# A change to a kernel

A Trainium2 kernel in raw Bass. Each change is traced through the code before it is run; then its result is given, and at the end why.

## The inputs

From the reference program:

~~~python
kernel_name = 'mk_conv_attn_hybrid_d2_conv_nchw256_r4_436eb7'
~~~

The reference program's inputs, by name, type and shape:

~~~text
x: float32 [16, 64, 16, 16]
L0_conv_W1: float32 [64, 64]
L0_conv_b1: float32 [64]
L0_conv_Wl: float32 [9, 256, 128]
L0_conv_bl: float32 [9, 128]
L0_conv_Wr: float32 [9, 256, 128]
L0_conv_Wf: float32 [128, 256]
L0_conv_bf: float32 [256]
L0_conv_W2: float32 [64, 64]
L0_conv_b2: float32 [64]
L1_attn_W_in: float32 [64, 256]
L1_attn_b_in: float32 [256]
L1_attn_W_conv: float32 [128, 128]
L1_attn_b_conv: float32 [128]
L1_attn_A_log: float32 [128, 16]
L1_attn_W_bc: float32 [128, 32]
L1_attn_b_bc: float32 [32]
L1_attn_W_dt: float32 [128, 128]
L1_attn_b_dt: float32 [128]
L1_attn_W_out: float32 [128, 64]
L1_attn_b_out: float32 [64]
L1_ffn_Wr: float32 [64, 8]
L1_ffn_br: float32 [8]
L1_ffn_ln_g: float32 [8, 64]
L1_ffn_ln_b: float32 [8, 64]
L1_ffn_W1: float32 [8, 64, 256]
L1_ffn_b1: float32 [8, 256]
L1_ffn_W2: float32 [8, 256, 64]
L1_ffn_b2: float32 [8, 64]
~~~

## The kernel

This version passes the check below. Parts that the changes do not touch are left out, as marked.

~~~python
import concourse.bass as bass
from concourse import mybir
from contextlib import ExitStack
B, D, HW = 16, 64, 256
HALF = B // 2
G = HALF
T = 2 * HW
HID, NODES, NE = 128, 64, 9
NODE = {"A": (0, 32), "B": (32, 48), "C": (48, 64)}
EDGES = [("A", "B"), ("B", "A"), ("A", "C"), ("C", "A"), ("B", "C"), ("C", "B"), ("A", "A"), ("B", "B"), ("C", "C")]
INNER, ST = 128, 16
BLK = INNER // ST
NBLK = INNER // BLK
SLOTS = NBLK // 2
CHUNKS = 4
BY_PE = (12, 13, 14, 15)
EXP_ORDER = (0, 1, 2, 3, 4, 5, 6, 7, 8, 9, 10, 12, 13, 11, 14, 15)
EXP, FH = 8, 256
KC = FH // 128
NROWS = EXP * KC + NE + 2 + 1 + 1 + 1 + EXP + 1 + EXP + EXP
EPS = 1e-5
R, _at = {}, 0
for _name, _n in (("b1", EXP * KC), ("bl", NE), ("b_in", 2), ("b_conv", 1), ("b_dt", 1),
                  ("b_out", 1), ("b2", EXP), ("cb2", 1), ("ln_g", EXP), ("ln_b", EXP)):
    R[_name] = _at
    _at += _n
assert _at == NROWS
SEMS = """ld_x0 ld_x1 ld_rows ld_wgn ld_wr ld_wl ld_wf ld_wssm ld_ffn ld_dup
pdt pu k_sel0 b0
gn_stat gn_agg gn_avg gn_dev gn_dsq gn_var gn_ln gn_rs gn_out
k_zero k_ident k_sel k_misc k_selu k_seld k_selw k_mask k_cw1 bbx bbcol
ht_mm ht_ev mu_ready wrs_ready o_mm c_mm bls_ready c_ev r_add r_ready out_mm out_ev y_mm res_ready
prep1 cols_ev wmt_ev a_exp a_neg a_selx prep2 wz bz b1c wbr ffn_g ffn_h ffn_l
cen1 sq1 var1 ln1 rs1 xn1 z_mm g_mm xc sg
dtz_mm b_mm c_rep_mm sp_abs sp_exp sp_ln sp_relu cs dt u dt_out u_out dt_in0 dt_in1 dt_in2 dt_pe u_in0 u_in1 u_in2 u_in3 col0 aexp
bm scan cm ysum
yg po t1 cen2 sq2 var2 ln2 rs2 lnq rq tn xn2 xh2 xl2
lg lgb m1 dd ex s1 ms1 o1 e2 m2 s2 s2r ms2 o2 den rden num wt wn vhi vlo wtr wtc wb_mm wb
f1 gl f2 me acc out_sem""".split()
def rep(ap, axis, n):
    v = ap.unsqueeze(axis)
    return v.broadcast_to([*v.shape[:axis], n, *v.shape[axis + 1:]])
def build(nc, x, cW1, cb1, Wl, bl, Wr, Wf, bf, cW2, cb2, W_in, b_in, W_conv, b_conv, A_log, W_bc, b_bc,
          W_dt, b_dt, W_out, b_out, fWr, fbr, ln_g, ln_b, W1, b1, W2, b2, out):
    fp32, f32r = mybir.dt.float32, mybir.dt.float32r
    ALU = mybir.AluOpType
    ACT = mybir.ActivationFunctionType
    AX = mybir.AxisListType.X
    dt_dram = nc.dram_tensor("dt_scratch", (2, BLK, NBLK, T), fp32, kind="Internal").ap()
    u_dram = nc.dram_tensor("u_scratch", (2, BLK, NBLK, T), fp32, kind="Internal").ap()
    ctx = ExitStack()
    with ctx:
        def sb(name, shape, dt=fp32):
            return ctx.enter_context(nc.sbuf_tensor(name, shape, dt))
        S = {n: ctx.enter_context(nc.semaphore(n)) for n in SEMS}
        def since(eng, name, count):
            if count <= 0:
                return
            eng.wait_ge(S[name], count)
        def so_far(g, ahead):
            return min(g + ahead, G)
# ... lines 62 to 88 left out
        bbcol = sb("bbcol", [128, 2])
# ... lines 90 to 109 left out
        xnt = sb("xnt", [128, HW])
        xc = sb("xc", [128, 2, T])
        sg = sb("sg", [128, 3, T])
        sp = sb("sp", [128, T])
        rl = sb("rl", [128, T])
        u = rl
        dts = sb("dts", [128, 2, T])
        Cs = sb("Cs", [128, 2, T])
        av = sb("av", [128, NBLK, T])
        ub = sb("ub", [128, NBLK, T])
        RING = 8
        hs = sb("hs", [128, RING, 2, T])
        ygs = sb("ygs", [128, T])
        t1 = sb("t1s", [128, 2, HW])
        sq2 = sb("sq2s", [128, HW])
        rs2 = sb("rs2s", [128, HW])
        rqs = sb("rqs", [128, HW])
        tns = sb("tns", [128, HW])
        xnt2 = sb("xnt2", [64, T])
        X2 = sb("X2", [128, T], f32r)
        rt = sb("rt", [128, 12, 4, EXP])
        rv = sb("rv", [128, 8, 4])
        vv = sb("vv", [128, 2, 2, 2, EXP])
        wT = sb("wT", [32, HW], f32r)
        wbs = sb("wbs", [128, EXP, HW])
        hb = sb("hb", [128, 4, T])
        mes = sb("mes", [128, 4, HW])
        acc = sb("accs", [128, 2, HW])
        def within(buf, at, shape):
            n = 1
            for d in shape:
                n *= d
            names = "abcd"[:len(shape)]
            view = buf[:, at:at + n]
            if len(shape) > 1:
                view = view.rearrange("p (" + " ".join(names) + ") -> p " + " ".join(names), **dict(zip(names[1:], shape[1:])))
            return view, at + n
        gn = hs[:, :, :, :].rearrange("p a b t -> p (a b t)")[:, 0:HALF * HW].rearrange("p (b f) -> p b f", b=HALF)
        buf0 = av[:, :, :].rearrange("p m t -> p (m t)")
        buf1 = ub[:, :, :].rearrange("p m t -> p (m t)")
        sel0 = hs[:, RING - 1, :, :].rearrange("p a t -> p (a t)")[:, 0:4 * 128].rearrange("p (m n) -> p m n", m=4)
        B0 = hs[:, RING - 2, 0, :]
        W1g = wbs[:, :, :]
        W1r = hb[:, :, :].rearrange("p r t -> p (r t)").rearrange("p (e f) -> p e f", e=EXP)
        Wrs_raw, at = within(buf0, 0, [NE, 2, HID])
        Wls, at = within(buf0, at, [NE, 2, HID])
        hT, at = within(buf0, at, [2, B, NODES])
        Wrsum, at = within(buf1, 0, [3, 2, HID])
        rT, at = within(buf1, at, [B, NODES])
        selWf, at = within(buf1[0:32], at, [EXP, 2, 64])
        Wfs, at = within(buf1, at, [HW])
        bfs, at = within(buf1, at, [HW])
        Wcv, at = within(buf1, at, [INNER])
        Asel, at = within(buf1, at, [ST, BLK])
        cb1s, at = within(buf1, at, [NODES])
        cW1bd, at = within(buf1, at, [2 * NODES])
        rows, at = within(buf1[0:NROWS], at, [128])
        assert at <= NBLK * T
        P = ctx.enter_context(nc.psum_tensor("P", [128, 8, 512], fp32))
        BB = 2
        XD, XA, XB, XC, YS = 3, 4, 5, 6, 7
        v = nc.vector
        a_ = nc.scalar
        pe = nc.tensor
        gp = nc.gpsimd
        def node_edges(t):
            return [i for i, (_, d) in enumerate(EDGES) if d == t]
# ... lines 177 to 179 left out
        def step_out(eng, g, p):
            eng.wait_ge(S["dt"], g + 1)
            eng.dma_start(dt_dram[p].rearrange("e j t -> j e t"), dts[:, p, :]).then_inc(S["dt_out"], 16)
            eng.wait_ge(S["u"], g + 1)
            eng.dma_start(u_dram[p].rearrange("e j t -> j e t"), u[:, :]).then_inc(S["u_out"], 16)
        def loads(c, g):
            return 16 * (g if c == 0 else g + 1)
        def sp_spread(sp_, g, p):
# ... lines 188 to 193 left out
            for c in range(CHUNKS):
# ... lines 195 to 199 left out
                if 4 * c not in BY_PE:
                    sp_.dma_start(av[:, 4 * c:4 * c + 4, :], rep(dt_dram[p][:, 4 * c:4 * c + 4, :], 0, ST)).then_inc(S[f"dt_in{c}"], 16)
                if c == (g == 0):
                    sp_.wait_ge(S["u_out"], 16 * (g + 1))
                sp_.dma_start(ub[:, 4 * c:4 * c + 4, :], rep(u_dram[p][:, 4 * c:4 * c + 4, :], 0, ST)).then_inc(S[f"u_in{c}"], 16)
        def sp_out(sp_, g, p):
            sp_.wait_ge(S["acc"], EXP * (g + 1))
            for h in range(2):
                sp_.dma_start(ov[h, :, g:g + 1, :], acc[64 * h:64 * h + 64, p:p + 1, :]).then_inc(S["out_sem"], 16)
        @block.sync
        def _(sp_):
# ... lines 211 to 215 left out
            for h in range(2):
                sp_.dma_start(cW1bd[64 * h:64 * h + 64, NODES * h:NODES * h + NODES], cW1).then_inc(S["ld_wgn"], 16)
            sp_.dma_start(cb1s[:, :], rep(cb1, 0, 128)).then_inc(S["ld_wgn"], 16)
            for fh in range(2):
                sp_.dma_start(Wrs_raw[:, :, fh, :], Wr[:, 128 * fh:128 * fh + 128, :].rearrange("i f n -> f i n")).then_inc(S["ld_wr"], 16)
            for fh in range(2):
                sp_.dma_start(Wls[:, :, fh, :], Wl[:, 128 * fh:128 * fh + 128, :].rearrange("i f n -> f i n")).then_inc(S["ld_wl"], 16)
            sp_.dma_start(Wfs[:, :], Wf).then_inc(S["ld_wf"], 16)
            sp_.dma_start(bfs[:, :], rep(bf, 0, 128)).then_inc(S["ld_wf"], 16)
            def row(name, ap, off=0):
                sp_.dma_start(rows[R[name] + off:R[name] + off + ap.shape[0], 0:ap.shape[-1]], ap).then_inc(S["ld_rows"], 16)
# ... lines 227 to 244 left out
            for h in range(2):
                sp_.dma_start(Wrt[64 * h:64 * h + 64, h, :], fWr).then_inc(S["ld_dup"], 16)
            sp_.dma_start(brs[:, :], rep(fbr, 0, 128)).then_inc(S["ld_dup"], 16)
            for g in range(2):
                sp_spread(sp_, g, g % 2)
# ... lines 250 to 255 left out
        def step_input(eng, by, g, p):
            eng.wait_ge(S["sp_ln"], g + 1)
            eng.wait_ge(S["sp_relu"], g + 1)
            since(eng, "dt_out", 16 * (g - 1))
            since(eng, "dt_pe", len(BY_PE) * (g - 1))
            by.tensor_tensor(dts[:, p, :], rl[:, :], sp[:, :], ALU.add).then_inc(S["dt"], 1)
            eng.wait_ge(S["dt"], g + 1)
            by.tensor_tensor(u[:, :], dts[:, p, :], xc[:, p, :], ALU.mult).then_inc(S["u"], 1)
        def pool_restart(eng, g, c):
            if 4 * c not in BY_PE:
                since(eng, f"dt_in{c}", loads(c, g))
            gp.memset(av[:, 4 * c:4 * c + 4, :].rearrange("p m (h f) -> p m h f", h=2)[:, :, :, 0:1], 0.0).then_inc(S["col0"], 1)
        def pool_slot(eng, g, p, n):
            eng.wait_ge(S["scan"], SLOTS * g + n + 1)
            if n == 0:
                eng.wait_ge(S["cs"], g + 1)
            at = (SLOTS * g + n) % RING
            gp.tensor_tensor(hs[:, at, :, :], hs[:, at, :, :],
                             rep(Cs[:, p, :], 1, 2), ALU.mult).then_inc(S["cm"], 1)
        def pool_acc(eng, g, p, e):
            eng.wait_ge(S["me"], EXP * g + e + 1)
            if e == 0:
                since(eng, "out_sem", 32 * g)
                prev = t1[:, p, :]
            else:
                eng.wait_ge(S["acc"], EXP * g + e)
                prev = acc[:, p, :]
            gp.tensor_tensor(acc[:, p, :], prev, mes[:, e % 4, :], ALU.add).then_inc(S["acc"], 1)
        def pool_x2(eng, g):
            eng.wait_ge(S["xh2"], g + 1)
            eng.wait_ge(S["cm"], min(SLOTS * (g + 1) + 2, SLOTS * G))
            since(eng, "acc", EXP * g)
            gp.tensor_tensor(X2[64:128, :], xnt2[:, :], X2[0:64, :], ALU.subtract).then_inc(S["xl2"], 1)
        def pool_router(eng, g):
            eng.wait_ge(S["xl2"], g + 1)
            eng.wait_ge(S["o2"], g + 1)
            gp.tensor_tensor(rt[:, 9], rt[:, 8], rep(rv[:, 2], 2, EXP), ALU.mult).then_inc(S["num"], 1)
            eng.wait_ge(S["num"], g + 1)
            gp.tensor_tensor(rt[:, 10], rt[:, 9], rt[:, 4], ALU.add).then_inc(S["wt"], 1)
            eng.wait_ge(S["wt"], g + 1)
            eng.wait_ge(S["rden"], g + 1)
            gp.tensor_tensor(rt[:, 11], rt[:, 10], rep(rv[:, 5], 2, EXP), ALU.mult).then_inc(S["wn"], 1)
            eng.wait_ge(S["wn"], g + 1)
            w4 = rt[:, 11].rearrange("p (q h) e -> p q h e", h=2)
            since(eng, "wtr", 2 * g)
            gp.tensor_copy(vv[:, :, :, 0, :].bitcast(f32r), w4).then_inc(S["vhi"], 1)
            eng.wait_ge(S["vhi"], g + 1)
            gp.tensor_tensor(vv[:, :, :, 1, :], w4, vv[:, :, :, 0, :], ALU.subtract).then_inc(S["vlo"], 1)
        @block.gpsimd
        def _(eng):
# ... lines 306 to 343 left out
            for k, m in enumerate(BY_PE):
                gp.tensor_copy(selD[:, k, :].rearrange("p (s e) -> p s e", e=BLK),
                               rep(ident[:, BLK * m:BLK * m + BLK], 1, ST)).then_inc(S["k_seld"], 1)
            for m in range(4):
                gp.tensor_copy(sel0[:, m, :].rearrange("p (s e) -> p s e", e=BLK),
                               rep(ident[:, BLK * m:BLK * m + BLK], 1, ST)).then_inc(S["k_sel0"], 1)
            eng.wait_ge(S["ld_wr"], 32)
            for ti, t in enumerate("ABC"):
                e0, e1, e2 = node_edges(t)
                gp.tensor_tensor(Wrsum[:, ti], Wrs_raw[:, e0], Wrs_raw[:, e1], ALU.add).then_inc(S["wrs_ready"], 1)
            eng.wait_ge(S["wrs_ready"], 3)
            for ti, t in enumerate("ABC"):
                gp.tensor_tensor(Wrsum[:, ti], Wrsum[:, ti], Wrs_raw[:, node_edges(t)[2]], ALU.add).then_inc(S["wrs_ready"], 1)
            eng.wait_ge(S["ld_ffn"], 32)
            eng.wait_ge(S["cols_ev"], 1)
            gp.tensor_tensor(W1g[:, :, :], W1r[:, :, :], rep(cols[:, R["ln_g"]:R["ln_g"] + EXP], 2, FH),
                             ALU.mult).then_inc(S["ffn_g"], 1)
            eng.wait_ge(S["ffn_h"], 1)
            gp.tensor_tensor(W1L[:, :, :], W1g[:, :, :], W1H[:, :, :], ALU.subtract).then_inc(S["ffn_l"], 1)
# ... lines 363 to 365 left out
            def body(i, p, nxt, nxt2, prev):
                q = 1 - p
                def weighted(lo):
                    if prev is not None:
                        for e in range(lo, lo + 2):
                            pool_acc(eng, prev, q, e)
                pool_slot(eng, i, p, 0)
                if i == 0:
                    pool_restart(eng, 0, 1)
                if nxt is not None:
                    step_input(eng, gp, nxt, q)
                if i > 0:
                    pool_restart(eng, i, 2)
                pool_slot(eng, i, p, 1)
                if prev is not None:
                    pool_x2(eng, prev)
                    pool_router(eng, prev)
                pool_slot(eng, i, p, 2)
                if i == 0:
                    pool_restart(eng, 0, 2)
                pool_slot(eng, i, p, 3)
                pool_slot(eng, i, p, 4)
                weighted(0)
                pool_slot(eng, i, p, 5)
                weighted(2)
                pool_slot(eng, i, p, 6)
                if nxt is not None and i > 0:
                    pool_restart(eng, nxt, 0)
                    pool_restart(eng, nxt, 1)
                weighted(4)
                pool_slot(eng, i, p, 7)
                if nxt is not None and i == 0:
                    pool_restart(eng, nxt, 0)
                    pool_restart(eng, nxt, 1)
                weighted(6)
# ... lines 401 to 406 left out
        def act_lnA1(eng, g, bank=XD):
            eng.wait_ge(S["cen1"], g + 1)
            since(eng, "var1", g)
            a_.activation(sq[:, :], P[:, bank, 0:HW], ACT.Square).then_inc(S["sq1"], 1)
        def act_lnA2(eng, g, bank=XD):
            eng.wait_ge(S["var1"], g + 1)
            since(eng, "xn1", g)
            a_.activation(rs[:, :], P[:, bank, HW:T], ACT.Ln, bias=epst[:, 0:1]).then_inc(S["ln1"], 1)
            eng.wait_ge(S["ln1"], g + 1)
            a_.activation(rs[:, :], rs[:, :], ACT.Exp, scale=-0.5).then_inc(S["rs1"], 1)
        def act_siluz(eng, g):
            eng.wait_ge(S["z_mm"], g + 1)
            since(eng, "c_rep_mm", g - 1)
            since(eng, "b_mm", g - 1)
            since(eng, "u", g - 1)
            a_.activation(xc[:, g % 2, :], P[:, XA, :], ACT.Silu, bias=bz[:, 0:1]).then_inc(S["xc"], 1)
        def act_silug(eng, g):
            eng.wait_ge(S["g_mm"], g + 1)
            since(eng, "yg", g - 2)
            a_.activation(sg[:, g % 3, :], P[:, XC, :], ACT.Silu, bias=cols[:, R["b_in"] + 1:R["b_in"] + 2]).then_inc(S["sg"], 1)
        def act_abs(eng, g):
            eng.wait_ge(S["dtz_mm"], g + 1)
            since(eng, "dt", g)
            a_.activation(sp[:, :], P[:, XA, :], ACT.Abs, bias=cols[:, R["b_dt"]:R["b_dt"] + 1]).then_inc(S["sp_abs"], 1)
        def act_softplus(eng, g):
            eng.wait_ge(S["sp_abs"], g + 1)
            a_.activation(sp[:, :], sp[:, :], ACT.Exp, scale=-1.0).then_inc(S["sp_exp"], 1)
            eng.wait_ge(S["sp_exp"], g + 1)
            a_.activation(sp[:, :], sp[:, :], ACT.Ln, bias=onet[:, 0:1]).then_inc(S["sp_ln"], 1)
        def act_c(eng, g, p):
            eng.wait_ge(S["c_rep_mm"], g + 1)
            since(eng, "cm", SLOTS * (g - 1))
            a_.activation(Cs[:, p, :], P[:, XC, :], ACT.Identity, bias=bbcol[:, 1:2]).then_inc(S["cs"], 1)
        def act_decay(eng, g, *blocks):
            for m in blocks:
                steps = av[:, m, :].rearrange("p (h f) -> p h f", h=2)[:, :, 1:HW]
                if m in BY_PE:
                    eng.wait_ge(S["dt_pe"], len(BY_PE) * g + BY_PE.index(m) + 1)
                    since(eng, "scan", SLOTS * (g - 1) + m // 2 + 1)
                    dt_of = P[:, (YS, XA)[m % 2], :].rearrange("p (h f) -> p h f", h=2)[:, :, 1:HW]
                elif g == 0 and m < 4:
                    eng.wait_ge(S["pdt"], m + 1)
                    dt_of = P[:, (YS, XB)[m % 2], :].rearrange("p (h f) -> p h f", h=2)[:, :, 1:HW]
                else:
                    if m % 4 == 0:
                        eng.wait_ge(S[f"dt_in{m // 4}"], loads(m // 4, g))
                    dt_of = steps
                a_.activation(steps, dt_of, ACT.Exp, scale=Aneg[:, m:m + 1]).then_inc(S["aexp"], 1)
        def act_lnF1(eng, g):
            eng.wait_ge(S["cen2"], g + 1)
            since(eng, "var2", g)
            a_.activation(sq2[:, :], P[:, XB, 0:HW], ACT.Square).then_inc(S["sq2"], 1)
        def act_lnF2(eng, g):
            eng.wait_ge(S["var2"], g + 1)
            since(eng, "tn", g)
            a_.activation(rs2[:, :], P[:, XB, HW:T], ACT.Ln, bias=epst[:, 0:1]).then_inc(S["ln2"], 1)
            since(eng, "xn2", 2 * g)
            a_.activation(rqs[:, :], P[:, XB, HW:T], ACT.Ln, scale=1.0 + EPS, bias=eps2t[:, 0:1]).then_inc(S["lnq"], 1)
            eng.wait_ge(S["ln2"], g + 1)
            a_.activation(rs2[:, :], rs2[:, :], ACT.Exp, scale=-0.5).then_inc(S["rs2"], 1)
            eng.wait_ge(S["lnq"], g + 1)
            a_.activation(rqs[:, :], rqs[:, :], ACT.Exp, scale=-0.5).then_inc(S["rq"], 1)
        def act_router(eng, g):
            eng.wait_ge(S["dd"], g + 1)
            a_.activation(rt[:, 2], rt[:, 1], ACT.Exp).then_inc(S["ex"], 1)
        def act_wt(eng, g):
            eng.wait_ge(S["wtr"], 2 * (g + 1))
            since(eng, "wb_mm", EXP * g)
            a_.activation(wT[:, :], P[0:32, XD, 0:HW], ACT.Copy).then_inc(S["wtc"], 1)
        def act_wb(eng, g, r):
            eng.wait_ge(S["wb_mm"], EXP * g + 2 * r + 2)
            if r == 0:
                since(eng, "me", EXP * g)
            a_.activation(wbs[:, 2 * r:2 * r + 2, :].rearrange("p e f -> p (e f)"), P[:, YS, :], ACT.Copy).then_inc(S["wb"], 1)
        def act_gelu(eng, g, p):
            for r in (2 * p, 2 * p + 1):
                eng.wait_ge(S["f1"], EXP * KC * g + r + 1)
                since(eng, "f2", EXP * KC * g + max(r - 3, 0))
                a_.activation(hb[:, r % 4, :], P[:, (XA, XB)[r % 2], :], ACT.Gelu, bias=b1c[:, r:r + 1]).then_inc(S["gl"], 1)
        @block.scalar
        def _(eng):
            for ap, src, sem in ((Wcv[:, :], W_conv, "ld_wssm"), (Als[:, :], A_log, "ld_wssm"), (Wins[0:64, :], W_in, "ld_wssm"),
                                 (Wins[64:128, :], W_in, "ld_wssm"), (Wbcs[:, :], W_bc, "ld_wssm"), (Wdts[:, :], W_dt, "ld_wssm"),
                                 *((Wouts[32 * q:32 * q + 32, :], W_out.rearrange("(c q e) n -> q c e n", c=4, q=4)[q], "ld_wssm") for q in range(4))):
                eng.dma_start(ap, src).then_inc(S[sem], 16)
            a_.preload_act_table_set("natural_log_exp_and_others")
            eng.wait_ge(S["k_misc"], 4)
            eng.wait_ge(S["gn_var"], 1)
            a_.activation(gvar[:, :], P[:, 0, 2 * HALF:3 * HALF], ACT.Ln, bias=epst[:, 0:1]).then_inc(S["gn_ln"], 1)
            eng.wait_ge(S["gn_ln"], 1)
            a_.activation(grs[:, :], gvar[:, :], ACT.Exp, scale=-0.5).then_inc(S["gn_rs"], 1)
            eng.wait_ge(S["prep1"], 4)
            eng.wait_ge(S["wmt_ev"], 2)
            a_.activation(Aexp[:, :], P[:, 7, 192:192 + NBLK], ACT.Exp).then_inc(S["a_exp"], 1)
            eng.wait_ge(S["ffn_g"], 1)
            a_.activation(W1H[:, :, :], W1g[:, :, :], ACT.Copy).then_inc(S["ffn_h"], 1)
            eng.wait_ge(S["r_add"], 3)
            for b in (0, HALF // 2):
                part = rT[:, :, :].rearrange("p (h b) n -> p h b n", h=2)[:, :, b:b + HALF // 2, :]
                a_.activation(part, part, ACT.Relu, scale=1.0 / 3.0).then_inc(S["r_ready"], 1)
            def body(i, p, nxt, nxt2, prev):
                q = 1 - p
                act_decay(eng, i, 4, 5, 6, 7)
                if i == 0:
                    step_out(eng, 1, 1)
                act_decay(eng, i, 8, 9)
                if prev is not None:
                    act_lnF1(eng, prev)
                act_decay(eng, i, 10)
                if prev is not None:
                    act_lnF2(eng, prev)
                if nxt is not None:
                    act_c(eng, nxt, q)
                act_decay(eng, i, 12)
                if nxt2 is not None:
                    act_lnA1(eng, nxt2)
                act_decay(eng, i, 13, 11)
                if nxt2 is not None:
                    act_lnA2(eng, nxt2)
                if prev is not None:
                    act_router(eng, prev)
                act_decay(eng, i, 14, 15)
                if prev is not None:
                    a_.preload_act_table_set("gelu_and_others")
                    for n in range(EXP):
                        act_gelu(eng, prev, n)
                        if n == 0:
                            act_wt(eng, prev)
                        if n in range(1, 5):
                            act_wb(eng, prev, n - 1)
                if nxt2 is not None:
                    a_.preload_act_table_set("silu_and_others")
                    act_siluz(eng, nxt2)
                    act_silug(eng, nxt2)
                a_.preload_act_table_set("natural_log_exp_and_others")
                if nxt is not None:
                    act_decay(eng, nxt, 0, 1)
                if nxt2 is not None:
                    act_abs(eng, nxt2)
                    act_softplus(eng, nxt2)
                if nxt is not None:
                    act_decay(eng, nxt, 2, 3)
            act_lnA1(eng, 0, XA)
            act_lnA2(eng, 0, XA)
            a_.preload_act_table_set("silu_and_others")
            act_siluz(eng, 0)
            act_silug(eng, 0)
            a_.preload_act_table_set("natural_log_exp_and_others")
            act_abs(eng, 0)
            act_softplus(eng, 0)
            act_c(eng, 0, 0)
            eng.wait_ge(S["b_mm"], 1)
            a_.activation(B0, P[:, BB, :], ACT.Identity, bias=bbcol[:, 0:1]).then_inc(S["b0"], 1)
            act_lnA1(eng, 1)
            eng.wait_ge(S["res_ready"], 4)
            act_decay(eng, 0, 0, 1)
            act_lnA2(eng, 1)
            act_decay(eng, 0, 2, 3)
            a_.preload_act_table_set("silu_and_others")
            act_siluz(eng, 1)
            act_silug(eng, 1)
            a_.preload_act_table_set("natural_log_exp_and_others")
            act_abs(eng, 1)
            act_softplus(eng, 1)
            for i in range(G):
                body(i, i % 2, i + 1 if i + 1 < G else None, i + 2 if i + 2 < G else None, i - 1 if i > 0 else None)
            act_lnF1(eng, G - 1)
            act_lnF2(eng, G - 1)
            act_router(eng, G - 1)
            a_.preload_act_table_set("gelu_and_others")
            for n in range(EXP):
                act_gelu(eng, G - 1, n)
                if n == 0:
                    act_wt(eng, G - 1)
                if n in range(1, 5):
                    act_wb(eng, G - 1, n - 1)
        ring = P[:, 0:2, :]
        def dve_slot(eng, g, n):
            c = n // 2
            if n == 0:
                eng.wait_ge(S["b_mm"], g + 1)
            if g == 0 and n < 2:
                eng.wait_ge(S["pu"], 2 * n + 2)
                eng.wait_ge(S["b0"], 1)
                v.tensor_tensor(ring, ring, rep(B0, 1, 2), ALU.mult).then_inc(S["bm"], 1)
            else:
                if n % 2 == 0:
                    eng.wait_ge(S[f"u_in{c}"], loads(c, g))
                since(eng, "scan", SLOTS * g + n)
                v.scalar_tensor_tensor(out=ring, in0=rep(P[:, BB, :], 1, 2), scalar=bbcol[:, 0:1], in1=ub[:, 2 * n:2 * n + 2, :],
                                       op0=ALU.add, op1=ALU.mult).then_inc(S["bm"], 1)
            eng.wait_ge(S["bm"], SLOTS * g + n + 1)
            eng.wait_ge(S["aexp"], NBLK * g + max(EXP_ORDER.index(2 * n), EXP_ORDER.index(2 * n + 1)) + 1)
            if n % 2 == 0:
                eng.wait_ge(S["col0"], 1 if 2 * n in BY_PE else (CHUNKS - 1) * g + c + 2)
            since(eng, "ysum", 4 * g + n // 2 + 1 - RING // 2)
            v.tensor_tensor_scan(hs[:, (SLOTS * g + n) % RING].rearrange("p a t -> p (a t)"), av[:, 2 * n:2 * n + 2, :].rearrange("p a t -> p (a t)"),
                                 ring.rearrange("p a t -> p (a t)"), 0.0, ALU.mult, ALU.add).then_inc(S["scan"], 1)
        def dve_xn(eng, g, bank=XD):
            eng.wait_ge(S["rs1"], g + 1)
            since(eng, "g_mm", g)
            v.tensor_tensor(xnt[:, :], P[:, bank, 0:HW], rs[:, :], ALU.mult).then_inc(S["xn1"], 1)
        def dve_relu(eng, g):
            bdt = cols[:, R["b_dt"]:R["b_dt"] + 1]
            eng.wait_ge(S["sp_abs"], g + 1)
            since(eng, "u_out", 16 * g)
            if g == 1:
                eng.wait_ge(S["pu"], 4)
            v.tensor_scalar(rl[:, :], P[:, XA, :], bdt, 0.0, ALU.add, ALU.max).then_inc(S["sp_relu"], 1)
        def dve_gate(eng, g):
            eng.wait_ge(S["ysum"], 4 * (g + 1))
            eng.wait_ge(S["sg"], g + 1)
            since(eng, "po", g)
            v.tensor_tensor(ygs[:, :], P[:, YS, :], sg[:, g % 3, :], ALU.mult).then_inc(S["yg"], 1)
        def dve_t1(eng, g, p):
            eng.wait_ge(S["po"], g + 1)
            v.scalar_tensor_tensor(out=t1[:, p, :], in0=P[:, XC, 0:HW], scalar=cols[:, R["b_out"]:R["b_out"] + 1],
                                   in1=res[:, slice(g * HW, g * HW + HW)], op0=ALU.add, op1=ALU.add).then_inc(S["t1"], 1)
        def dve_lnF(eng, g):
            eng.wait_ge(S["rs2"], g + 1)
            since(eng, "lg", 2 * g)
            v.tensor_tensor(tns[:, :], P[:, XB, 0:HW], rs2[:, :], ALU.mult).then_inc(S["tn"], 1)
        def dve_xn2(eng, g):
            eng.wait_ge(S["rq"], g + 1)
            since(eng, "xl2", g)
            for h in range(2):
                q = slice(64 * h, 64 * h + 64)
                v.tensor_tensor(xnt2[:, HW * h:HW * h + HW], P[q, XB, 0:HW], rqs[q, :], ALU.mult).then_inc(S["xn2"], 1)
            eng.wait_ge(S["xn2"], 2 * (g + 1))
            since(eng, "f1", EXP * KC * g)
            v.tensor_copy(X2[0:64, :], xnt2[:, :]).then_inc(S["xh2"], 1)
        def dve_router1(eng, g):
            eng.wait_ge(S["lg"], 2 * (g + 1))
            v.tensor_tensor(rt[:, 0], P[:, XC, 0:4 * EXP].rearrange("p (c e) -> p c e", e=EXP),
                            rep(brs[:, :], 1, 4), ALU.add).then_inc(S["lgb"], 1)
            eng.wait_ge(S["lgb"], g + 1)
            v.tensor_reduce(rv[:, 0], rt[:, 0], AX, ALU.max).then_inc(S["m1"], 1)
            eng.wait_ge(S["m1"], g + 1)
            since(eng, "ex", g)
            v.tensor_tensor(rt[:, 1], rt[:, 0], rep(rv[:, 0], 2, EXP), ALU.subtract).then_inc(S["dd"], 1)
        def dve_router2(eng, g):
            bc = lambda k: rep(rv[:, k], 2, EXP)
            eng.wait_ge(S["ex"], g + 1)
            since(eng, "wn", g)
            v.scalar_tensor_tensor(out=rt[:, 3], in0=rt[:, 2], scalar=1.0, in1=rank[:, :, :], op0=ALU.is_ge, op1=ALU.mult).then_inc(S["s1"], 1)
            eng.wait_ge(S["s1"], g + 1)
            v.tensor_reduce(rv[:, 1], rt[:, 3], AX, ALU.max).then_inc(S["ms1"], 1)
            eng.wait_ge(S["ms1"], g + 1)
            v.tensor_tensor(rt[:, 4], rt[:, 3], bc(1), ALU.is_equal).then_inc(S["o1"], 1)
            eng.wait_ge(S["o1"], g + 1)
            v.scalar_tensor_tensor(out=rt[:, 5], in0=rt[:, 4], scalar=-2.0, in1=rt[:, 2], op0=ALU.mult, op1=ALU.add).then_inc(S["e2"], 1)
            eng.wait_ge(S["e2"], g + 1)
            v.tensor_reduce(rv[:, 2], rt[:, 5], AX, ALU.max).then_inc(S["m2"], 1)
            eng.wait_ge(S["m2"], g + 1)
            v.tensor_tensor(rt[:, 6], rt[:, 5], bc(2), ALU.is_equal).then_inc(S["s2"], 1)
            v.tensor_scalar(rv[:, 4], rv[:, 2], 1.0, None, ALU.add).then_inc(S["den"], 1)
            eng.wait_ge(S["s2"], g + 1)
            v.tensor_tensor(rt[:, 7], rt[:, 6], rank[:, :, :], ALU.mult).then_inc(S["s2r"], 1)
            eng.wait_ge(S["den"], g + 1)
            v.reciprocal(rv[:, 5], rv[:, 4]).then_inc(S["rden"], 1)
# ... lines 667 to 670 left out
        def dve_expert(eng, g, e):
            if e % 2 == 0:
                eng.wait_ge(S["f2"], EXP * KC * g + 2 * KC * (e // 2 + 1))
                eng.wait_ge(S["wb"], EXP // 2 * g + e // 2 + 1)
            since(eng, "acc", EXP * g + max(e - 3, 0))
            v.scalar_tensor_tensor(out=mes[:, e % 4, :], in0=P[:, (XC, XD)[e // 2 % 2], HW * (e % 2):HW * (e % 2) + HW],
                                   scalar=cols[:, R["b2"] + e:R["b2"] + e + 1], in1=wbs[:, e, :],
                                   op0=ALU.add, op1=ALU.mult).then_inc(S["me"], 1)
        @block.vector
        def _(eng):
# ... lines 681 to 693 left out
            eng.wait_ge(S["gn_dev"], 2)
            v.tensor_tensor(gdev[:, 0, :], gdev[:, 0, :], gdev[:, 0, :], ALU.mult).then_inc(S["gn_dsq"], 1)
            eng.wait_ge(S["gn_dsq"], 1)
            v.tensor_tensor(gdev[:, 1, :], gdev[:, 0, :], mv[:, :, 1], ALU.add).then_inc(S["gn_dsq"], 1)
            eng.wait_ge(S["gn_rs"], 1)
            for b in range(HALF):
                v.tensor_scalar(gn[:, b, :], rv3[:, b, :], gmean[:, b:b + 1], grs[:, b:b + 1], ALU.subtract, ALU.mult).then_inc(S["gn_out"], 1)
            eng.wait_ge(S["k_ident"], 1)
            v.tensor_reduce(mask8[:, :], ident[:, :].rearrange("p (j e) -> p e j", e=BLK), AX, ALU.add).then_inc(S["k_mask"], 1)
            eng.wait_ge(S["ld_wssm"], 160)
            eng.wait_ge(S["k_mask"], 1)
            v.tensor_tensor(Asel[:, :, :], rep(Als[:, :], 2, BLK), rep(mask8[:, :], 1, ST), ALU.mult).then_inc(S["a_selx"], 1)
            def features(fh):
                for c in range(2):
                    eng.wait_ge(S["ht_mm"], 2 * fh + c + 1)
                    v.tensor_tensor(hT[:, fh].rearrange("p (h b) n -> p b h n", h=2)[:, 4 * c:4 * c + 4],
                                    P[:, 2 * fh + c, :].rearrange("p (b h n) -> p b h n", h=2, n=NODES),
                                    rep(rep(cb1s[:, :], 1, 2), 1, 4), ALU.add).then_inc(S["ht_ev"], 1)
            eng.wait_ge(S["ld_wgn"], 48)
            features(0)
            features(1)
            eng.wait_ge(S["ld_rows"], 17 * 16)
            v.tensor_copy(bbx[:, :, :], rep(bbc[:, :], 2, BLK)).then_inc(S["bbx"], 1)
            eng.wait_ge(S["ht_ev"], 4)
            for ti, t in enumerate("ABC"):
                lo, hi = NODE[t]
                for fh in range(2):
                    v.tensor_reduce(mu[:, ti, fh, :], hT[:, fh, :, lo:hi], AX, ALU.add).then_inc(S["mu_ready"], 1)
            eng.wait_ge(S["mu_ready"], 6)
            for ti, t in enumerate("ABC"):
                lo, hi = NODE[t]
                v.tensor_scalar(mu[:, ti], mu[:, ti], 1.0 / (hi - lo), None, ALU.mult).then_inc(S["mu_ready"], 1)
            eng.wait_ge(S["prep1"], 4)
            v.tensor_copy(bbcol[:, :], P[:, 7, 208:210]).then_inc(S["bbcol"], 1)
# ... lines 728 to 756 left out
            for ti, t in enumerate("ABC"):
# ... lines 758 to 760 left out
                v.tensor_tensor(rT[:, :, lo:hi], P[:, bank, at:at + B * n].rearrange("p (b n) -> p b n", n=n),
                                rep(cT[:, ti, :], 2, n), ALU.add).then_inc(S["r_add"], 1)
            eng.wait_ge(S["k_zero"], 8)
            for k in range(4):
# ... lines 765 to 769 left out
            def outputs(c):
                eng.wait_ge(S["out_mm"], c + 1)
                v.tensor_tensor(gn[:, 2 * c:2 * c + 2, :], P[:, c, :].rearrange("p (b f) -> p b f", f=HW),
                                rep(bfs[:, :], 1, 2), ALU.add).then_inc(S["out_ev"], 1)
            def residual(c):
                eng.wait_ge(S["y_mm"], c + 1)
                v.scalar_tensor_tensor(out=res[:, 512 * c:512 * c + 512], in0=P[:, 4 + c, :], scalar=cols[:, R["cb2"]:R["cb2"] + 1],
                                       in1=res[:, 512 * c:512 * c + 512], op0=ALU.add, op1=ALU.add).then_inc(S["res_ready"], 1)
            outputs(0)
            outputs(1)
# ... lines 780 to 784 left out
            residual(3)
            def body(i, p, nxt, nxt2, prev):
                q = 1 - p
                def experts(lo):
                    if prev is not None:
                        dve_expert(eng, prev, lo)
                        dve_expert(eng, prev, lo + 1)
                dve_slot(eng, i, 0)
                if i == 0:
                    dve_xn(eng, 1)
                elif nxt is not None:
                    dve_relu(eng, nxt)
                if prev is not None:
                    dve_gate(eng, prev)
                    dve_t1(eng, prev, q)
                dve_slot(eng, i, 1)
                if i == 0:
                    dve_relu(eng, 1)
                if prev is not None:
                    dve_lnF(eng, prev)
                    dve_xn2(eng, prev)
                    dve_router1(eng, prev)
                if i > 0 and nxt2 is not None:
                    dve_xn(eng, nxt2)
                if prev is not None:
                    dve_router2(eng, prev)
                dve_slot(eng, i, 2)
                if i == 0:
                    eng.wait_ge(S["prep2"], 3)
                    v.tensor_tensor(b1c[:, :], P[:, XB, 0:EXP * KC], cols[:, R["b1"]:R["b1"] + EXP * KC], ALU.add).then_inc(S["b1c"], 1)
                dve_slot(eng, i, 3)
                if i == 0:
                    dve_xn(eng, 2)
                dve_slot(eng, i, 4)
                experts(0)
                dve_slot(eng, i, 5)
                experts(2)
                dve_slot(eng, i, 6)
                experts(4)
                dve_slot(eng, i, 7)
                experts(6)
# ... lines 826 to 838 left out
        def pe_sum(eng, g, k):
            eng.wait_ge(S["cm"], SLOTS * g + 2 * k + 2)
            if k == 0:
                since(eng, "yg", g)
                eng.wait_ge(S["aexp"], NBLK * g + EXP_ORDER.index(14) + 1)
                since(eng, "wb", EXP // 2 * min(g, G - 1))
            for q in range(4):
                n = 2 * k + q // 2
                last = pe.matmul(P[32 * q:32 * q + 32, YS, :], selS[:, k, :], hs[:, (SLOTS * g + n) % RING, q % 2, :],
                                 start=(k == 0), stop=(k == 3))
            last.then_inc(S["ysum"], 1)
        def pe_cenA(eng, g, bank=XD):
            since(eng, "me", EXP * (g - 3))
            pe.matmul(P[:, bank, 0:HW], cen_m[:, :], res[:, slice(g * HW, g * HW + HW)], start=True, stop=True).then_inc(S["cen1"], 1)
        def pe_varA(eng, g, bank=XD):
            eng.wait_ge(S["sq1"], g + 1)
            pe.matmul(P[:, bank, HW:T], avg_m[:, :], sq[:, :], start=True, stop=True).then_inc(S["var1"], 1)
        def pe_projz(eng, g):
            eng.wait_ge(S["xn1"], g + 1)
            since(eng, "sp_relu", g)
            since(eng, "aexp", NBLK * (g - 1))
            since(eng, "gl", EXP * KC * (g - 2) - 1)
            for h in range(2):
                last = pe.matmul(P[:, XA, HW * h:HW * h + HW], Wzs[:, h, :], xnt[:, :], start=True, stop=True)
            last.then_inc(S["z_mm"], 1)
        def pe_projg(eng, g):
            since(eng, "cs", g)
            since(eng, "me", EXP * (g - 2) - 2)
            for h in range(2):
                last = pe.matmul(P[:, XC, HW * h:HW * h + HW], Wgs[:, h, :], xnt[:, :], start=True, stop=True)
            last.then_inc(S["g_mm"], 1)
        def pe_dtz(eng, g):
            eng.wait_ge(S["xc"], g + 1)
            pe.matmul(P[:, XA, :], Wdts[:, :], xc[:, g % 2, :], start=True, stop=True).then_inc(S["dtz_mm"], 1)
        def pe_b(eng, g):
            eng.wait_ge(S["xc"], g + 1)
            since(eng, "bm", SLOTS * g)
            pe.matmul(P[:, BB, :], Wrep[:, 0].rearrange("p s e -> p (s e)"), xc[:, g % 2, :], start=True, stop=True).then_inc(S["b_mm"], 1)
        def pe_c(eng, g):
            eng.wait_ge(S["sg"], g + 1)
            since(eng, "t1", g - 1)
            pe.matmul(P[:, XC, :], Wrep[:, 1].rearrange("p s e -> p (s e)"), xc[:, g % 2, :], start=True, stop=True).then_inc(S["c_rep_mm"], 1)
        def pe_po(eng, g):
            eng.wait_ge(S["yg"], g + 1)
            since(eng, "me", EXP * g)
            eng.wait_ge(S["sg"], so_far(g, 3))
            for h in range(2):
                last = pe.matmul(P[64 * h:64 * h + 64, XC, 0:HW], Wouts[:, :], ygs[:, HW * h:HW * h + HW], start=True, stop=True)
            last.then_inc(S["po"], 1)
        def pe_cenF(eng, g, p):
            eng.wait_ge(S["t1"], g + 1)
            since(eng, "gl", EXP * KC * g)
            pe.matmul(P[:, XB, 0:HW], cen_m[:, :], t1[:, p, :], start=True, stop=True).then_inc(S["cen2"], 1)
        def pe_varF(eng, g):
            eng.wait_ge(S["sq2"], g + 1)
            pe.matmul(P[:, XB, HW:T], avg_m[:, :], sq2[:, :], start=True, stop=True).then_inc(S["var2"], 1)
        def pe_spread(eng, g, m):
            eng.wait_ge(S["dt"], g + 1)
            if m == 12:
                since(eng, "yg", g)
            elif m == 13:
                eng.wait_ge(S["sp_relu"], so_far(g, 2))
            else:
                eng.wait_ge(S["aexp"], NBLK * g + EXP_ORDER.index(m - 2) + 1)
            pe.matmul(P[:, (YS, XA)[m % 2], :], selD[:, m - BY_PE[0], :], dts[:, g % 2, :],
                      start=True, stop=True).then_inc(S["dt_pe"], 1)
        def pe_dt0(eng, m):
            if m >= 2:
                eng.wait_ge(S["aexp"], m - 1)
            pe.matmul(P[:, (YS, XB)[m % 2], :], sel0[:, m, :], dts[:, 0, :], start=True, stop=True).then_inc(S["pdt"], 1)
        def pe_u0(eng, m):
            pe.matmul(P[:, m % 2, :], sel0[:, m, :], u[:, :], start=True, stop=True).then_inc(S["pu"], 1)
        def pe_router(eng, g):
            eng.wait_ge(S["tn"], g + 1)
            eng.wait_ge(S["cs"], so_far(g, 3))
            for q in range(2):
                pe.matmul(P[:, XC, 2 * EXP * q:2 * EXP * q + 2 * EXP], tns[:, 128 * q:128 * q + 128],
                          Wrt[:, :, :].rearrange("p h e -> p (h e)"), start=True, stop=True).then_inc(S["lg"], 1)
        def pe_wt(eng, g):
            eng.wait_ge(S["vlo"], g + 1)
            eng.wait_ge(S["xn1"], so_far(g, 4))
            since(eng, "me", EXP * g)
            for q in range(2):
                pe.transpose(P[0:32, XD, 128 * q:128 * q + 128], vv[:, q].rearrange("p h r e -> p (h r e)"), ident[:, :]).then_inc(S["wtr"], 1)
        def pe_wb(eng, g, r):
            if r == 0:
                eng.wait_ge(S["wtc"], g + 1)
            else:
                eng.wait_ge(S["wb"], EXP // 2 * g + r)
            for e in (2 * r, 2 * r + 1):
                pe.matmul(P[:, YS, HW * (e % 2):HW * (e % 2) + HW], selW[:, e, :], wT[:, :],
                          start=True, stop=True).then_inc(S["wb_mm"], 1)
        def pe_f1(eng, g, r):
            e, k = r // KC, r % KC
            if r == 0:
                eng.wait_ge(S["xl2"], g + 1)
                eng.wait_ge(S["sp_relu"], so_far(g, 2))
                eng.wait_ge(S["aexp"], NBLK * so_far(g, 2))
            if r >= 2:
                eng.wait_ge(S["gl"], EXP * KC * g + r - 1)
            bank = (XA, XB)[r % 2]
            pe.matmul(P[:, bank, :], W1H[:, e, 128 * k:128 * k + 128], X2[:, :], start=True, stop=False)
            pe.matmul(P[:, bank, :], W1L[:, e, 128 * k:128 * k + 128], X2[:, :], start=False, stop=True).then_inc(S["f1"], 1)
# ... lines 942 to 955 left out
        def pe_pair(eng, g, p):
            if p < EXP:
                pe_f1(eng, g, 2 * p)
                pe_f1(eng, g, 2 * p + 1)
            if p > 0:
                pe_f2(eng, g, 2 * p - 2)
                pe_f2(eng, g, 2 * p - 1)
        def pe_warm(eng, n, bank=YS):
            for _ in range(n):
                pe.matmul(P[:, bank, :], W1H[:, 0, 0:128], W1H[:, 0:2, :].rearrange("p e f -> p (e f)"), start=True, stop=True)
        @block.tensor
        def _(eng):
# ... lines 968 to 974 left out
            def features(fh):
                for b in range(HALF):
                    if fh == 0:
                        eng.wait_ge(S["gn_out"], b + 1)
                    last = pe.matmul(P[:, 2 * fh + b // 4, 128 * (b % 4):128 * (b % 4) + 128], gn[:, b, 128 * fh:128 * fh + 128],
                                     cW1bd[:, :], start=True, stop=True)
                    if b % 4 == 3:
                        last.then_inc(S["ht_mm"], 1)
# ... lines 983 to 1015 left out
            def outputs(c):
                eng.wait_ge(S["r_ready"], c // 2 + 1)
                for b in range(2 * c, 2 * c + 2):
                    for h in range(2):
                        last = pe.matmul(P[64 * h:64 * h + 64, c, HW * (b % 2):HW * (b % 2) + HW], rT[:, HALF * h + b, :], Wfs[:, :],
                                         start=True, stop=True)
                last.then_inc(S["out_mm"], 1)
            def mixed(c):
                eng.wait_ge(S["out_ev"], c + 1)
                pe.matmul(P[:, 4 + c, :], cW2bd[:, :], gn[:, 2 * c:2 * c + 2, :].rearrange("p b f -> p (b f)"), start=True, stop=True).then_inc(S["y_mm"], 1)
# ... lines 1026 to 1048 left out
            pe_c(eng, 0)
            eng.wait_ge(S["k_sel0"], 4)
            eng.wait_ge(S["dt"], 1)
            pe_dt0(eng, 0)
# ... lines 1053 to 1058 left out
            pe_dt0(eng, 3)
            eng.wait_ge(S["scan"], 1)
            pe_u0(eng, 2)
            pe_u0(eng, 3)
# ... lines 1063 to 1074 left out
            def body(i, p, nxt, nxt2, prev):
                q = 1 - p
                if prev is not None:
                    pe_po(eng, prev)
                pe_spread(eng, i, 12)
                if prev is not None:
                    pe_cenF(eng, prev, q)
                    eng.wait_ge(S["sp_relu"], so_far(i, 2))
                    pe_warm(eng, 2, XA)
                    pe_varF(eng, prev)
                if nxt is not None:
                    pe_c(eng, nxt)
                pe_spread(eng, i, 13)
                if nxt2 is not None:
                    pe_cenA(eng, nxt2)
                if prev is not None:
                    pe_router(eng, prev)
                pe_spread(eng, i, 14)
                if nxt2 is not None:
                    pe_varA(eng, nxt2)
                pe_spread(eng, i, 15)
                if prev is not None:
                    eng.wait_ge(S["xl2"], prev + 1)
                    pe_warm(eng, 4, XB)
                    pe_pair(eng, prev, 0)
                    pe_wt(eng, prev)
                    pe_warm(eng, 3)
                    for n in range(1, 5):
                        pe_pair(eng, prev, n)
                        pe_wb(eng, prev, n - 1)
                    for n in range(5, 8):
                        pe_pair(eng, prev, n)
                if nxt2 is not None:
                    pe_projz(eng, nxt2)
                    pe_projg(eng, nxt2)
                if prev is not None:
                    pe_pair(eng, prev, 8)
                if nxt is not None:
                    pe_b(eng, nxt)
                if nxt2 is not None:
                    pe_dtz(eng, nxt2)
                for k in range(4):
                    pe_sum(eng, i, k)
            for i in range(G):
                if i == 1:
                    eng.wait_ge(S["k_selw"], 1)
                    eng.wait_ge(S["ld_dup"], 64)
                    eng.wait_ge(S["ffn_l"], 1)
                    eng.wait_ge(S["b1c"], 1)
                body(i, i % 2, i + 1 if i + 1 < G else None, i + 2 if i + 2 < G else None, i - 1 if i > 0 else None)
            pe_po(eng, G - 1)
# ... lines 1126 to 1140 left out
_INS = [('x', 'x'), ('L0_conv_W1', 'cW1'), ('L0_conv_b1', 'cb1'), ('L0_conv_Wl', 'Wl'), ('L0_conv_bl', 'bl'),
# ... lines 1142 to 1147 left out
def kernel(**inputs):
# ... lines 1149 to 1154 left out
    for name, short in _INS:
        a = _np.ascontiguousarray(inputs[name])
        arrays[f"in_{name}"] = a
        args[short] = nc.dram_tensor(f"in_{name}", a.shape, _mybir.dt.from_np(a.dtype), kind="ExternalInput").ap()
    args["out"] = nc.dram_tensor("out_0", (B, D, 16, 16), _mybir.dt.float32, kind="ExternalOutput").ap()
# ... lines 1160 to 1163 left out
~~~

## The check

Each version is built for the chip and then run in the instruction-level simulator with its race detector on. The run must end, and the outputs must be finite and agree with the reference within bounds. A version can fail by a data race, a semaphore race, a deadlock, NaN or inf, wrong values, a read of memory that it has not written, or a refusal by the build. The simulator fills memory that was never written with NaN and refuses most reads of bytes that still belong to an earlier tile.

## Change 1, to the kernel above

~~~diff
--- before.py
+++ after.py
@@ -26,7 +26,7 @@
     _at += _n
 assert _at == NROWS
 SEMS = """ld_x0 ld_x1 ld_rows ld_wgn ld_wr ld_wl ld_wf ld_wssm ld_ffn ld_dup
-pdt pu k_sel0 b0
+pdt pu k_sel0 b0 bs pbm
 gn_stat gn_agg gn_avg gn_dev gn_dsq gn_var gn_ln gn_rs gn_out
 k_zero k_ident k_sel k_misc k_selu k_seld k_selw k_mask k_cw1 bbx bbcol
 ht_mm ht_ev mu_ready wrs_ready o_mm c_mm bls_ready c_ev r_add r_ready out_mm out_ev y_mm res_ready
@@ -119,6 +119,8 @@
         ub = sb("ub", [128, NBLK, T])
         RING = 8
         hs = sb("hs", [128, RING, 2, T])
+        Bs = sb("Bs", [128, T])
+        POOLED = 2
         ygs = sb("ygs", [128, T])
         t1 = sb("t1s", [128, 2, HW])
         sq2 = sb("sq2s", [128, HW])
@@ -281,6 +283,12 @@
                 eng.wait_ge(S["acc"], EXP * g + e)
                 prev = acc[:, p, :]
             gp.tensor_tensor(acc[:, p, :], prev, mes[:, e % 4, :], ALU.add).then_inc(S["acc"], 1)
+        def pool_product(eng, g):
+            n = POOLED
+            eng.wait_ge(S["bs"], g + 1)
+            eng.wait_ge(S[f"u_in{n // 2}"], 16 * (g + 1))
+            at = ub[:, 2 * n:2 * n + 2, :]
+            gp.tensor_tensor(at, at, rep(Bs[:, :], 1, 2), ALU.mult).then_inc(S["pbm"], 1)
         def pool_x2(eng, g):
             eng.wait_ge(S["xh2"], g + 1)
             eng.wait_ge(S["cm"], min(SLOTS * (g + 1) + 2, SLOTS * G))
@@ -379,6 +387,9 @@
                 pool_slot(eng, i, p, 1)
                 if prev is not None:
                     pool_x2(eng, prev)
+                    eng.wait_ge(S["xl2"], prev + 1)
+                pool_product(eng, i)
+                if prev is not None:
                     pool_router(eng, prev)
                 pool_slot(eng, i, p, 2)
                 if i == 0:
@@ -437,6 +448,10 @@
             eng.wait_ge(S["c_rep_mm"], g + 1)
             since(eng, "cm", SLOTS * (g - 1))
             a_.activation(Cs[:, p, :], P[:, XC, :], ACT.Identity, bias=bbcol[:, 1:2]).then_inc(S["cs"], 1)
+        def act_b(eng, g):
+            eng.wait_ge(S["b_mm"], g + 1)
+            since(eng, "pbm", g)
+            a_.activation(Bs[:, :], P[:, BB, :], ACT.Identity, bias=bbcol[:, 0:1]).then_inc(S["bs"], 1)
         def act_decay(eng, g, *blocks):
             for m in blocks:
                 steps = av[:, m, :].rearrange("p (h f) -> p h f", h=2)[:, :, 1:HW]
@@ -506,6 +521,7 @@
                 a_.activation(part, part, ACT.Relu, scale=1.0 / 3.0).then_inc(S["r_ready"], 1)
             def body(i, p, nxt, nxt2, prev):
                 q = 1 - p
+                act_b(eng, i)
                 act_decay(eng, i, 4, 5, 6, 7)
                 if i == 0:
                     step_out(eng, 1, 1)
@@ -581,27 +597,33 @@
                 if n in range(1, 5):
                     act_wb(eng, G - 1, n - 1)
         ring = P[:, 0:2, :]
+        def products(g, n):
+            return (SLOTS - 1) * g + n - (n > POOLED)
         def dve_slot(eng, g, n):
             c = n // 2
             if n == 0:
                 eng.wait_ge(S["b_mm"], g + 1)
-            if g == 0 and n < 2:
-                eng.wait_ge(S["pu"], 2 * n + 2)
-                eng.wait_ge(S["b0"], 1)
-                v.tensor_tensor(ring, ring, rep(B0, 1, 2), ALU.mult).then_inc(S["bm"], 1)
+            if n == POOLED:
+                eng.wait_ge(S["pbm"], g + 1)
+                src = ub[:, 2 * n:2 * n + 2, :]
             else:
-                if n % 2 == 0:
+                src = ring
+                if g == 0 and n < 2:
+                    eng.wait_ge(S["pu"], 2 * n + 2)
+                    eng.wait_ge(S["b0"], 1)
+                    v.tensor_tensor(ring, ring, rep(B0, 1, 2), ALU.mult).then_inc(S["bm"], 1)
+                else:
                     eng.wait_ge(S[f"u_in{c}"], loads(c, g))
-                since(eng, "scan", SLOTS * g + n)
-                v.scalar_tensor_tensor(out=ring, in0=rep(P[:, BB, :], 1, 2), scalar=bbcol[:, 0:1], in1=ub[:, 2 * n:2 * n + 2, :],
-                                       op0=ALU.add, op1=ALU.mult).then_inc(S["bm"], 1)
-            eng.wait_ge(S["bm"], SLOTS * g + n + 1)
+                    since(eng, "scan", SLOTS * g + n)
+                    v.scalar_tensor_tensor(out=ring, in0=rep(P[:, BB, :], 1, 2), scalar=bbcol[:, 0:1], in1=ub[:, 2 * n:2 * n + 2, :],
+                                           op0=ALU.add, op1=ALU.mult).then_inc(S["bm"], 1)
+                eng.wait_ge(S["bm"], products(g, n + 1))
             eng.wait_ge(S["aexp"], NBLK * g + max(EXP_ORDER.index(2 * n), EXP_ORDER.index(2 * n + 1)) + 1)
             if n % 2 == 0:
                 eng.wait_ge(S["col0"], 1 if 2 * n in BY_PE else (CHUNKS - 1) * g + c + 2)
             since(eng, "ysum", 4 * g + n // 2 + 1 - RING // 2)
             v.tensor_tensor_scan(hs[:, (SLOTS * g + n) % RING].rearrange("p a t -> p (a t)"), av[:, 2 * n:2 * n + 2, :].rearrange("p a t -> p (a t)"),
-                                 ring.rearrange("p a t -> p (a t)"), 0.0, ALU.mult, ALU.add).then_inc(S["scan"], 1)
+                                 src.rearrange("p a t -> p (a t)"), 0.0, ALU.mult, ALU.add).then_inc(S["scan"], 1)
         def dve_xn(eng, g, bank=XD):
             eng.wait_ge(S["rs1"], g + 1)
             since(eng, "g_mm", g)
@@ -872,7 +894,8 @@
             pe.matmul(P[:, XA, :], Wdts[:, :], xc[:, g % 2, :], start=True, stop=True).then_inc(S["dtz_mm"], 1)
         def pe_b(eng, g):
             eng.wait_ge(S["xc"], g + 1)
-            since(eng, "bm", SLOTS * g)
+            since(eng, "bm", products(g, 0))
+            since(eng, "bs", g)
             pe.matmul(P[:, BB, :], Wrep[:, 0].rearrange("p s e -> p (s e)"), xc[:, g % 2, :], start=True, stop=True).then_inc(S["b_mm"], 1)
         def pe_c(eng, g):
             eng.wait_ge(S["sg"], g + 1)
~~~

### Trace

1. The diff, hunk by hunk.
- SEMS: adds `bs` and `pbm`.
- Buffers: `Bs` [128, 512] fp32 (2 KiB per partition) and `POOLED = 2`.
- `pool_product`: Pool multiplies `ub[:, 4:6, :]` in place by `Bs`; waits `bs` and `u_in1`; increments `pbm`.
- Pool body: the product sits after `pool_x2`, before `pool_router`.
- `act_b`: ScalarE reads `P[:, BB, :]` (bank 2) into `Bs`, called first in ACT's body.
- `dve_slot`: slot 2 drops its product, its `bm` increment and the `u_in1` wait, and scans from `ub`; `bm` becomes 7 per step through `products`.
- `pe_b`: waits `bm >= products(g, 0)` and `bs >= g`.

2. Count of `bm`. `products(g, n) = 7g + n - (n > 2)`. At g=0: slot 0 waits products(0,1)=1, slot 1 waits 2, slot 3 waits products(0,4)=3, slot 7 waits products(0,8)=7. At g=3, slot 0 waits 22 and slot 7 waits 28. At g=7, slot 7 waits 56, the total. `pe_b(g)` waits 7g, which is every product of step g-1. The arithmetic holds. The other possible `bm` waiter is the printed-out part of `sp_spread` (lines 188 to 199), which the diff does not alter; whether it names `bm` or `scan` cannot be read.

3. Does `pool_product` wait for the right load? `u_in1` gets 16 per step, step 0 included, since `loads(1, g) = 16(g+1)`. The wait is `16 * (g + 1)`: 16, 64 at g=3, 128 at g=7. DVE no longer waits `u_in1` before slot 3 reads `ub[:, 6:8, :]`. However slot 2 waits `pbm >= g+1`, and Pool issued that product only after its own `u_in1` wait, so the order carries over to slot 3.

4. `ub[:, 4:6, :]` after the product: the reader is now the slot 2 scan instead of the slot 2 product. The next load into it is `sp_spread` for g+1. If its hidden wait counts `scan`, it covers the scan. The printed lines show the av load of the same chunk beside it, and av is read by that scan, but the deciding wait line is left out.

5. `Bs` reuse. Written by `act_b(g)` after `since(eng, "pbm", g)`, so product g-1 has read it. Product g waits `bs >= g+1`. At g=0: no wait, write, bs=1, Pool reads, pbm=1. At g=7: pbm 7, bs 8, pbm 8. Ordered both ways.

6. Operands. Pool touches only SBUF (`ub`, `Bs`), as required. The slot 2 scan takes `av` and `ub`, both starting at partition 0, so no quadrant mismatch. `hs` slot 2 is reused under `ysum >= 4g - 2`, unchanged. The ring product of slot 3 still waits `scan >= 8g+3`, so scan 1's read of banks 0 and 1 is long finished. The space total cannot be formed, and growth is 2 KiB.

7. Could the new Pool wait deadlock at step 0? DVE's slot 2 needs pbm=1, and Pool reaches the product after slot 0, `pool_restart(0, 1)`, `step_input(1)` and slot 1. `step_input(1)` needs `sp_relu` 2 and `sp_ln` 2. DVE runs `dve_relu(1)` before slot 2; ACT runs `act_softplus(1)` before body 0. Then ACT's first item is `act_b(0)`, with b_mm already 1. No item needs scan 3. It closes.

8. Could a later step deadlock, say i=3? Pool's product follows `pool_x2(2)`, which needs `xh2` 3 from `dve_xn2(2)`. That sits before DVE's slot 2. It needs `rq` from `act_lnF2(2)`, after ACT's decays 4 to 10, none of which needs Pool's product 3. DVE's `dve_router2(2)` needs `ex`, given after decays 13 and 11; decay 13 waits PE's spread and `scan >= 23`, from step 2. `act_b(3)` needs b_mm 4; `pe_b(3)` in PE's body 2 needs xc 4, bm 21 and bs 3. bm 21 is DVE's slot 7 of step 2, and bs 3 is ACT's body 2. No cycle. At i=7 the same items run with nxt absent.

9. Bank 2. Who touches `P[:, BB, :]` now? PE writes it in `pe_b`; DVE reads it in the `scalar_tensor_tensor` of slots 0, 1, 3 to 7; ACT reads it in `act_b` and, once before step 0, for `B0`. PE's write against ACT's read: `since(eng, "bs", g)` orders the rewrite behind the earlier read, and `b_mm` orders the new read. That pair closes.

10. What orders ACT's read against DVE's reads? At g=0, slots 0 and 1 read `B0` from SBUF, slot 2 reads nothing in bank 2, and slot 3 comes after pbm=1, which follows bs=1. Ordered.

11. At g=1: `act_b(1)` waits `b_mm >= 2` and `pbm >= 1`. DVE's slot 0 waits `b_mm >= 2`, `u_in0 >= loads(0, 1) = 16` and `scan >= 8`, then reads bank 2 over all 128 partitions. Slot 0's product does not wait `bs`. ACT reaches `act_b(1)` after `act_decay(1, 0, 1)`, abs and softplus of step 2, and `act_decay(1, 2, 3)`.
Does any of these follow DVE's slot 0 or slot 1 product? `act_abs(2)` waits `dtz_mm` 3 and `dt` 2; the decays wait `dt_in0`. None waits bm 8 or 9. In the other direction, scan 0 waits aexp for blocks 0 and 1, and scan 1 for block 3, all before `act_b(1)` in ACT's queue. Slot 1's product waits only `scan >= 9`, after DVE's gate and t1 of step 0. So nothing orders `act_b(1)` with slot 0's or slot 1's product in either direction.

12. Is read against read a fault? The Trainium skill's PSUM page says two engines on one bank and quadrant at the same time collide, ScalarE read with VectorE read included, and that colliding readers mostly get wrong data. The kept code respects this: `dve_relu` waits `sp_abs`, though its input needs only `dtz_mm`, so DVE reads XA after ACT; `dve_xn2` waits for ACT's reads of XB; slots 0 and 1 at g=0 wait `b0`. The new read has no such line. It recurs for every g from 1 to 7.

13. Weighing. Counts, Pool product, `Bs` reuse and liveness close on printed lines. The hidden `sp_spread` wait remains unseen. The open pair is ACT's `act_b(g)` against DVE's slot 0 and slot 1 products on bank 2 from g=1. It is unordered on every schedule, and the detector should be expected to name it as a PSUM bank conflict. A pass would require it to disregard read against read.

Verdict before the run: it fails with a data race (chance of passing: 29 in 100).

### Result

The version failed with a data race.

~~~text
PsumBankConflict: PSUM bank conflict (core 0): Activation READ(P) and the earlier DVE READ(P) both use PSUM bank 2, partitions 0-31, and nothing orders them: the earlier instruction is DVE instruction #105 and engine Activation is only synchronized with DVE instructions through #103.
Prior Instruction I-2184 : DVE TensorScalarPtr wait:S[scan]>=8 out=[dt.float32@P_set:[[4096, 128], [1, 1024]]] in=[dt.float32@P_set+1024:[[4096, 128], [0, 2], [1, 512]], dt.float32@bbcol_set:[[2, 128], [1, 1]], dt.float32@ub_set:[[8192, 128], [1, 1024]]] op0=AluOpType.add reverse0=False op1=AluOpType.mult reverse1=False apply_transpose=False is_tensor_scalar_addr=False is_scalar_tensor_tensor=True is_tensor_tensor_scan=False negate_second_output=False  update:S[bm]++1
Current Instruction I-1044 : ACT Activation wait:S[pbm]>=1 out=[dt.float32@Bs_set:[[512, 128], [1, 512]]] in=[dt.float32@P_set+1024:[[4096, 128], [1, 512]], dt.float32@bbcol_set:[[2, 128], [1, 1]], 1, 0] func=ActivationFunctionType.Identity  update:S[bs]++1
~~~

## Trying a fix

Step 11 found it: DVE #105 is slot 0's product (`scan` >= 8, g=1), unordered with `act_b(1)` (`pbm` >= 1) on bank 2. A repair must put the products behind `bs`, only in the branch that reads that bank: at g=0, ACT reaches `act_b(0)` only after `dve_xn(1)`.

~~~diff
--- before.py
+++ after.py
@@ -616,4 +616,5 @@
                     eng.wait_ge(S[f"u_in{c}"], loads(c, g))
                     since(eng, "scan", SLOTS * g + n)
+                    eng.wait_ge(S["bs"], g + 1)
                     v.scalar_tensor_tensor(out=ring, in0=rep(P[:, BB, :], 1, 2), scalar=bbcol[:, 0:1], in1=ub[:, 2 * n:2 * n + 2, :],
                                            op0=ALU.add, op1=ALU.mult).then_inc(S["bm"], 1)
~~~

From g=1 slot 0 waits for `bs` g+1, so every DVE read of bank 2 follows ACT's read. The new risk is a cycle: before `act_b(g)` ACT needs `dtz_mm` g+2, `dt` g+1 and the decays of blocks 0 to 3, all fed by step g-1. At g=0 only slots 3 to 7 wait, after `pbm`. What remains is the left-out wait in `sp_spread`, which could count `bm`. Chance of passing: 79 in 100.

The patched version passed the check.

The run confirms that waiting on `bs` ends the conflict and closes no cycle; the patched version was not run on a chip. The patch cures the fault. From g=1, DVE's slot 0 product no longer overlaps the ScalarE work queued before `act_b`. The word "must" in the try claims too much: by the printed waits, `act_b(g)` could instead wait for `bm` 7g+2, behind the products of slots 0 and 1; that order was not run. One detail of the forecast, "before `act_b(g)` ACT needs `dtz_mm` g+2", fails at g=7, because ACT's body 6 has no `nxt2`. Calling `act_b` earlier would not by itself order the two reads.

## Why change 1 failed

The deciding rule comes from the Trainium skill's PSUM page: two engines that access one bank and quadrant at the same time collide, even when both only read. In the passing kernel ScalarE read a `pe_b` result in bank 2 once, for `B0`. DVE used `B0` behind `b0` before it first read such a result there, and afterwards only DVE read them. On a chip an overlap raises the collision error and mostly corrupts the reads (not run).

The trace in hindsight. Step 11 decided it, and step 12 supplied the read-against-read rule. Step 3 is false where it says that DVE no longer waits `u_in1` before slot 3: the diff removes `if n % 2 == 0:` and keeps `eng.wait_ge(S[f"u_in{c}"], loads(c, g))` in the inner `else`, so slot 3 waits `u_in1` itself. For the same reason step 11 is wrong that slot 1's product waits only `scan` >= 9: it also waits `u_in0`, which slot 0 has already waited for. Neither slip changes the verdict. The `b0` example in step 12 is weak support, since those slots read `B0` in SBUF and need that wait for data. Step 4 rested on the left-out lines of `sp_spread`; the failing run did not settle it, and the patched version passed with those lines unchanged. The failing run settles that the check counts two reads as a bank conflict. The same conflict at slot 1 and in later steps is likely, but the message does not name it.

To carry over. When a change gives a second engine an access to a PSUM bank, look for a wait, or a chain of waits, that orders it with each access of another engine to the same bank and 32-partition quadrant, reads included. A shared wait on the matmul orders neither reader behind the other.
